# A change to a kernel

A Trainium2 kernel in raw Bass. Each change is traced through the code before it is run; then its result is given, and at the end why.

## The inputs

The reference program's inputs, by name, type and shape:

~~~text
x: float32 [3327, 256]
adj: float32 [3327, 3327]
L0_gnn_W: float32 [256, 256]
L0_gnn_a: float32 [512, 1]
L0_gnn_wtrans: float32 [512, 256]
L1_gnn_W: float32 [256, 256]
L1_gnn_b: float32 [256]
L2_gnn_weight: float32 [256, 256]
L3_gnn_t: float32 [1]
L3_gnn_weight: float32 [256, 256]
~~~

## The kernel

This version passes the check below. Parts that the changes do not touch are left out, as marked.

~~~python
from contextlib import ExitStack
import numpy as np
import concourse.bass as bass
from concourse import mybir
P = 128
F32 = mybir.dt.float32
F16 = mybir.dt.float16
F8 = mybir.dt.float8e4
U8 = mybir.dt.uint8
I32 = mybir.dt.int32
ALU = mybir.AluOpType
ACT = mybir.ActivationFunctionType
AX = mybir.AxisListType
N, F = 3327, 256
TILES = -(-N // P)
NP = TILES * P
PAIRS = TILES // 2
FB = F // P
# ... lines 19 to 25 left out
def general_program(nc, io, prefix="g_"):
    adj, adj_t, w_att_t, a_vec, wtrans, w1, b1, w2_t, t3, w3, out = (
        io[n] for n in ("adj", "adj_t", "w_att_t", "a_vec", "wtrans", "w1", "b1", "w2_t", "t3", "w3", "out"))
    with ExitStack() as ctx:
        def sb(name, shape, dt=F32):
            return ctx.enter_context(nc.sbuf_tensor(prefix + name, shape, dt))
        def ps(name):
            return ctx.enter_context(nc.psum_tensor(prefix + name, [P, 512], F32))
        def sem(name):
            return ctx.enter_context(nc.semaphore(prefix + name))
        xs = sb("xs", [P, TILES, F])
        h = sb("h", [P, TILES, F])
        ident = sb("ident", [P, P])
        ones = sb("ones", [P, P])
        w_att_sb = sb("w_att_sb", [P, FB, F])
        a_sb = sb("a_sb", [P, 2, FB])
# ... lines 42 to 46 left out
        wa = sb("wa", [P, 2, F])
        s_col = sb("s_col", [P, TILES])
        t_nodes = sb("t_nodes", [P, TILES])
# ... lines 50 to 55 left out
        rstd = sb("rstd", [P, TILES])
# ... lines 57 to 67 left out
        yt_sb = sb("yt_sb", [P, 2 * F])
# ... lines 69 to 72 left out
        ep = [ps(f"ep{i}") for i in range(2)]
# ... lines 74 to 76 left out
        wa_done = sem("wa_done")
# ... lines 78 to 133 left out
                    def step(inst, n):
                        inst.then_inc(lv, 1)
                        v.wait_ge(lv, n + 1)
                        return n + 1
# ... lines 138 to 216 left out
        elu = sem("elu")
        NG = len(GROUPS)
        VT = 17
        with nc.Block() as block:
# ... lines 221 to 236 left out
                        def step(inst, n):
                            inst.then_inc(vq, 1)
                            v.wait_ge(vq, base + n)
# ... lines 240 to 291 left out
            def _(pe):
                pe.nop().then_inc(tpd, 1)
                pe.nop().then_inc(ypd, 1)
                with pe.Fori(0, PAIRS) as k:
                    for p in range(2):
# ... lines 297 to 313 left out
                        for c in range(2 * FB):
                            tr = pe.transpose(ep[0][:, c * P:(c + 1) * P], y_sb[:, c * P:(c + 1) * P], ident[:])
                        tr.then_inc(epd, 1)
                        pe.wait_ge(epc, t + 1)
                        for c in range(2 * FB):
                            mm = pe.matmul(op[0][:, 0:F], yt_sb[:, c * P:(c + 1) * P], wtrans_sb[:, c, :],
                                           start=(c == 0), stop=(c == 2 * FB - 1))
                        mm.then_inc(opd, 1)
        def graph_layer(layer):
# ... lines 323 to 330 left out
            with nc.Block() as block:
# ... lines 332 to 339 left out
                def _(pe):
                    for p in range(2):
                        pe.nop().then_inc(y_done[p], 1)
                    with pe.Fori(0, PAIRS) as k:
                        for p in range(2):
# ... lines 345 to 347 left out
                            for j in range(TILES):
                                mm = pe.matmul(yp[p][:, 0:F], abuf[:, p, j * P:(j + 1) * P], h[:, j, :],
# ... lines 350 to 352 left out
                            for c in range(FB):
                                tr = pe.transpose(ep[p][:, c * P:(c + 1) * P], y_sb[:, p * F + c * P:p * F + (c + 1) * P], ident[:])
                            tr.then_inc(zt_done, 1)
                            pe.wait_ge(zt_here, t + 1)
                            for c in range(FB):
                                mm = pe.matmul(op[p][:, 0:F], yt_sb[:, p * F + c * P:p * F + (c + 1) * P], w_sb[layer][:, c, :],
# ... lines 359 to 401 left out
        with nc.Block() as block:
            @block.sync
            def _(sp):
                full = (TILES - 1) * P
                sp.dma_start(out[0:full, :].rearrange("(t p) f -> p t f", p=P), xs[:, 0:TILES - 1, :]).then_inc(stored, 16)
                sp.dma_start(out[full:N, :], xs[0:N - full, TILES - 1, :]).then_inc(stored, 16)
                sp.wait_ge(stored, 32)
def fast_program(nc, io, general, prefix="f_"):
    with ExitStack() as ctx:
        def sb(name, shape, dt=F32):
            return ctx.enter_context(nc.sbuf_tensor(prefix + name, shape, dt))
        def sem(name):
            return ctx.enter_context(nc.semaphore(prefix + name))
        HALF = TILES // 2
        HW = HALF * P
        UB = 4
        xs = sb("xs", [P, TILES, F])
        ident = sb("ident", [P, P])
        ones = sb("ones", [P, P])
        w_att_sb = sb("w_att_sb", [P, FB, F])
        a_sb = sb("a_sb", [P, 2, FB])
        wtrans_sb = sb("wtrans_sb", [P, 2 * FB, F])
        w_sb = {l: sb(f"w{l}_sb", [P, FB, F]) for l in (1, 2, 3)}
        b_row = sb("b_row", [P, F])
        t_col = sb("t_col", [P, 1])
# ... lines 427 to 440 stand in the diff
        t_nodes = sb("t_nodes", [P, TILES])
        s_rows = sb("s_rows", [TILES, P])
        ext = sb("ext", [P, 2])
# ... lines 444 to 450 left out
        neg_mean = sb("neg_mean", [P, TILES])
# ... lines 452 to 454 left out
        dinv, rstd = root[:, 0, :], root[:, 1, :]
# ... lines 456 to 458 left out
        bad = sb("bad", [P, 2 * TILES])
        flags = sb("flags", [P, 4])
        ubuf = sb("ubuf", [P, UB, F])
# ... lines 462 to 465 left out
        tb = sb("tb", [P, 2 * F])
        y_sb = sb("y_sb", [P, 2, 2 * F])
        quad = y_sb[:].rearrange("p r (b f) -> p (r b) f", b=2)
        yt_sb = sb("yt_sb", [P, 2 * F])
        ex = sb("ex", [P, F])
        w_res = sb("w_res", [P, F])
# ... lines 472 to 479 left out
        bank_a = [ps(f"bank_a{p}") for p in range(2)]
        bank_b = [ps(f"bank_b{p}") for p in range(2)]
        bank_c = [ps(f"bank_c{p}") for p in range(2)]
        ep, op = ps("ep"), ps("op")
# ... lines 484 to 489 left out
        w_here = sem("w_here")
# ... lines 491 to 494 left out
        wa_done = sem("wa_done")
        mean_done = sem("mean_done")
        cen = sem("cen")
# ... lines 498 to 503 stand in the diff
        s_stored = sem("s_stored")
        extd = sem("extd")
        expd = sem("expd")
        xlo = sem("xlo")
        xhi = sem("xhi")
        ud = sem("ud")
        adj_here = [sem(f"adj_here{i}") for i in range(2)]
        s_here = [sem(f"s_here{i}") for i in range(2)]
        cast_done = sem("cast_done")
        check_done = sem("check_done")
        a8_stored = [sem(f"a8_stored{i}") for i in range(2)]
        score_done = sem("score_done")
        masks_done = sem("masks_done")
        main_done = sem("main_done")
# ... lines 518 to 545 left out
        vp = sem("vp")
# ... lines 547 to 551 left out
        XCH = [(0, 6), (6, 14), (14, 20), (20, 26)]
        X1_RUNS = [(0, 10), (10, 14), (14, TILES - 2), (TILES - 2, TILES - 1), (TILES - 1, TILES)]
        LN0 = [(0, XCH[2][1]), (XCH[2][1], TILES)]
        LN1 = [(0, TILES - 2), (TILES - 2, TILES - 1), (TILES - 1, TILES)]
# ... lines 556 to 561 stand in the diff
                pair(k, False)
        with nc.Block() as block:
            @block.sync
            def _(sp):
                def wait(signal, value):
                    sp.wait_ge(signal, value)
                    if not isinstance(value, int):
                        sp.sem_inc(waited, 1)
                for c, (j0, j1) in enumerate(XCH):
                    sp.dma_start(xs[:, j0:j1, :], io["x"][:, j0:j1, :]).then_inc(x_here[c], 16)
                def load_half(t, hf):
                    sp.dma_start(adj32[:, hf, :], adj_t[bass.ds(t * P, P), hf * HW:(hf + 1) * HW])\
                      .then_inc(adj_here[hf], 16)
                def load_s(t, p):
                    sp.dma_start(s_tile[:, p, :], s_dram[bass.ds(t, 1), :].broadcast_to([P, P])).then_inc(s_here[p], 16)
                def pair(k, first):
                    for p in range(2):
                        t = 2 * k + p
                        for hf in range(2):
                            if not (first and p == 0):
                                wait(cast_done, 2 * t + hf - 1)
                                wait(check_done, 2 * t + hf - 1)
                            load_half(t, hf)
                        if first and p == 0:
                            wait(st_done, 2)
                            sp.dma_start(s_dram, s_rows[:]).then_inc(s_stored, 16)
                            wait(s_stored, 16)
                        if not first:
                            wait(score_done, 2 * t - 2)
                        load_s(t, p)
                        if not (first and p == 0):
                            wait(cast_done, 2 * t)
                            sp.dma_start(a8_dram[bass.ds(t - 1, 1), :, :].rearrange("a p c -> p (a c)"),
                                         a8[:, 1 - p, :].bitcast(U8)).then_inc(a8_stored[1 - p], 16)
                in_pairs(sp, pair)
                wait(cast_done, 2 * TILES)
                sp.dma_start(a8_dram[TILES - 1], a8[:, 1, :].bitcast(U8)).then_inc(a8_stored[1], 16)
# ... lines 599 to 631 left out
                for p in range(2):
                    wait(stored[p], 16 * PAIRS)
            @block.gpsimd
            def _(g):
                g.memset(minus_half[:], -0.5).then_inc(always, 1)
                g.wait_ge(always, 1)
                def inverse_root(lo, hi, which, turn):
                    g.wait_ge(ln, turn)
                    g.tensor_tensor(root[:, which, lo:hi], base[:, which, lo:hi], minus_half[:, which, lo:hi], ALU.pow)\
# ... lines 641 to 646 stand in the diff
                    for side in range(2):
                        g.tensor_tensor(xh[1, 0][:, bass.ds(j, 1), side * F:(side + 1) * F], ubuf[:, p:p + 1, :],
                                        colx[:, 1, side:side + 1, bass.ds(j, 1)].broadcast_to([P, 1, F]), ALU.mult)\
                         .then_inc(xhp, 1)
                with g.Fori(0, UB_ROUNDS) as k:
# ... lines 652 to 670 left out
            def _(a):
                def settle():
                    a.sem_inc(waited, 1)
                a.dma_start(w_att_sb[:], io["w_att_t"].rearrange("(c p) f -> p c f", p=P)).then_inc(w_here, 16)
                a.dma_start(a_sb[:], io["a_vec"].rearrange("p (s c) -> p s c", s=2)).then_inc(w_here, 16)
                a.dma_start(ident[:], io["ident"]).then_inc(w_here, 16)
                a.dma_start(wtrans_sb[:], io["wtrans"].rearrange("(c p) f -> p c f", p=P)).then_inc(late_here, 16)
                for layer, w in ((1, "w1"), (2, "w2_t"), (3, "w3")):
                    a.dma_start(w_sb[layer][:], io[w].rearrange("(c p) f -> p c f", p=P)).then_inc(late_here, 16)
                a.dma_start(b_row[:], io["b1"].rearrange("(a f) -> a f", a=1).broadcast_to([P, F])).then_inc(late_here, 16)
                a.dma_start(t_col[:], io["t3"].rearrange("(a f) -> a f", a=1).broadcast_to([P, 1])).then_inc(late_here, 16)
                def cast(t, p, pair_k, first):
                    for hf in range(2):
                        a.wait_ge(adj_here[hf], 16 * t + 16)
                        if hf == 0 and not first:
                            a.wait_ge(a8_stored[p], 16 * pair_k)
                            a.wait_ge(masks_done, 4 * t - 4)
                        settle()
# ... lines 689 to 705 stand in the diff
                        a.activation(xh[0, 0][:, bass.ds(j, 1), s * F:(s + 1) * F], ubuf[:, p:p + 1, :], ACT.Copy,
                                     scale=colx[:, 0, s, bass.ds(j, 1)]).then_inc(xhi, 1)
                a.wait_ge(expd, 2)
# ... lines 709 to 712 left out
                def x0_step(j, p):
                    a.wait_ge(xlo, 4 * (j - UB) + 4)
# ... lines 715 to 722 left out
                x0_high(TILES - 1, (TILES - 1) % UB)
                a.wait_ge(extd, 3)
                a.activation(fac[:].rearrange("p t g -> p g t"), farg[:], ACT.Exp).then_inc(expd, 1)
# ... lines 726 to 734 stand in the diff
                    a.wait_ge(small, A_STEPS * t + A_STEPS)
# ... lines 736 to 754 stand in the diff
                        a.wait_ge(scale_done, 1 + max(0, run - 2))
                    for j in range(lo, hi + 1):
                        if j < hi:
# ... lines 758 to 762 left out
                        if j > lo:
                            b = j - 1
                            a.wait_ge(ud, TILES + b + 1)
                            a.wait_ge(freed, b + 1)
# ... lines 767 to 778 left out
                for layer in L:
                    def product(t, p):
                        a.wait_ge(mm_done[layer], t + 1)
                        if layer == 2:
                            a.activation(y_sb[:, p, 0:F], bank_a[p][:, 0:F], ACT.Copy).then_inc(z_done[2], 1)
# ... lines 784 to 787 left out
                    def turned(t):
                        a.wait_ge(zt_psum[layer], t + 1)
                        a.activation(yt_sb[:, 0:F], ep[:, 0:F], ACT.Copy).then_inc(zt_done[layer], 1)
                    def pair(k, first):
                        for p in range(2):
                            t = 2 * k + p
                            if not (first and p == 0):
                                turned(t - 1)
                            product(t, p)
# ... lines 797 to 799 left out
            def _(pe):
                def settle():
                    pe.sem_inc(waited, 1)
                pe.wait_ge(vp, 1)
                with pe.Fori(0, 12):
                    for _ in range(2):
                        pe.matmul(bank_b[0][:, 0:P], ones[:], ones[:], start=True, stop=True)
                pe.wait_ge(w_here, 48)
                for f in range(FB):
                    for c in range(FB):
# ... lines 810 to 835 stand in the diff
                pe.matmul(op[:, 0:2 * P], ones[:], y_sb[:, 0, 0:2 * P], start=True, stop=True).then_inc(extd, 1)
                def turn(t, p, done, ready, blocks, per=1):
                    pe.wait_ge(ready, per * t + per)
                    for c in range(blocks):
                        tr = pe.transpose(ep[:, c * P:(c + 1) * P], y_sb[:, p, c * P:(c + 1) * P], ident[:])
                    tr.then_inc(done, 1)
                def project(t, w, blocks, turned, done):
                    pe.wait_ge(turned, t + 1)
                    for c in range(blocks):
                        mm = pe.matmul(op[:, 0:F], yt_sb[:, c * P:(c + 1) * P], w[:, c, :],
                                       start=(c == 0), stop=(c == blocks - 1))
                    mm.then_inc(done, 1)
                def attention_epilogue(t, p, part, first=False):
                    if part == 0:
                        turn(t, p, yt_psum, y_done, 2 * FB, 2)
                    else:
                        if first:
                            pe.wait_ge(late_here, 16 * 6)
                        else:
# ... lines 855 to 887 stand in the diff
                    if part == 0:
                        turn(t, p, zt_psum[layer], z_done[layer], FB)
                    else:
                        if first and layer == 1:
                            pe.wait_ge(x_done, TILES)
                        elif first:
# ... lines 894 to 897 left out
                for layer in L:
# ... lines 899 to 903 left out
                    def tile(q, p, r, n):
# ... lines 905 to 909 left out
                        for j in range(TILES):
                            if j in (10, 20):
                                layer_epilogue(layer, t - 1, 1 - p, (10, 20).index(j))
                            mm = block(j, p, r)
                        mm.then_inc(mm_done[layer], 1)
                    at = {(0, 18): 0, (1, 4): 1} if layer < 3 else {(0, 12): 0, (0, 22): 1}
# ... lines 916 to 937 left out
                    if layer == 1:
                        pe.wait_ge(flagd, 1)
                        pe.matmul(bank_c[0][:, 0:1], ones[:], flags[:, 3:4], start=True, stop=True).then_inc(flagd, 1)
# ... lines 941 to 945 left out
            def _(v):
                def settle():
                    v.sem_inc(waited, 1)
                v.memset(ones[:], 1.0).then_inc(vp, 1)
                v.memset(dcol[:], 1.0).then_inc(vp, 1)
                def chain(sem, n):
                    count = [n]
                    def step(inst):
                        inst.then_inc(sem, 1)
                        count[0] += 1
                        v.wait_ge(sem, count[0])
                    return step
                def means(step, lo, hi):
                    step(v.tensor_tensor(mean[:, lo:hi], stats[:, lo:hi, 1], stats[:, lo:hi, 4], ALU.add))
                    step(v.tensor_scalar(neg_mean[:, lo:hi], mean[:, lo:hi], -0.5, None, ALU.mult))
                def variances(step, lo, hi):
                    far, var = apart[:, lo:hi], base[:, 1, lo:hi]
                    step(v.tensor_tensor(far, stats[:, lo:hi, 1], stats[:, lo:hi, 4], ALU.subtract))
                    step(v.scalar_tensor_tensor(far, far, 0.25, far, ALU.mult, ALU.mult))
# ... lines 965 to 975 stand in the diff
                    for j in range(j0, j1):
                        v.bn_stats(stats[:, j, :], xs[:, j, :]).then_inc(vst, 1)
                    v.wait_ge(vst, j1)
# ... lines 979 to 1000 stand in the diff
                step(v.tensor_scalar(y_sb[:, 0, P:2 * P], ident[:], ext[:, 1:2], None, ALU.mult))
                v.wait_ge(extd, 1)
                step(v.tensor_reduce(ext[:, 0:1], op[:, 0:P], AX.X, ALU.max))
                step(v.tensor_reduce(ext[:, 1:2], op[:, P:2 * P], AX.X, ALU.min))
                for g, rate in enumerate((1.0, ALPHA)):
                    step(v.tensor_scalar(colx[:, g, 0, :], t_nodes[:], ext[:, 0:1], rate, ALU.subtract, ALU.mult))
                    last = v.tensor_scalar(colx[:, g, 1, :], t_nodes[:], ext[:, 1:2], -rate, ALU.subtract, ALU.mult)
                    if g == 0:
                        step(last)
                last.then_inc(extd, 1)
# ... lines 1011 to 1013 left out
                v.wait_ge(vp, WA_COPIED)
                step(v.tensor_copy(dcol[:, :, :, 0:2], cview))
                step(v.tensor_tensor(dcol[:, :, :, 2:4], cview, dcol[:, :, :, 0:2], ALU.subtract))
# ... lines 1017 to 1049 stand in the diff
                            v.wait_ge((xhi, xhp)[g], 2 * j + side + 1)
                            cols = slice(side * F, (side + 1) * F)
                            v.scalar_tensor_tensor(xh[g, 1][:, bass.ds(j, 1), cols], ubuf[:, p:p + 1, :],
                                                   colx[:, g, side, bass.ds(j, 1)], xh[g, 0][:, bass.ds(j, 1), cols],
                                                   ALU.mult, ALU.subtract).then_inc(xlo, 1)
                with v.Fori(0, UB_ROUNDS) as k:
# ... lines 1056 to 1066 left out
                v.tensor_scalar(farg[:, 3, :], farg[:, 3, :], SPREAD - 1.0, None, ALU.min).then_inc(extd, 1)
                v.wait_ge(late_here, 96)
                v.wait_ge(xlo, 4 * TILES)
# ... lines 1070 to 1077 left out
                def combine(t, p):
                    n = A_STEPS * t
                    v.wait_ge(main_done, t + 1)
                    cs = csb[:]
                    v.tensor_copy(cs, bank_c[p][:, 0:10].rearrange("p (g c) -> p g c", g=2)).then_inc(small, 1)
                    v.wait_ge(small, n + 1)
                    v.tensor_tensor(dsum[:].rearrange("p (g s) -> p g s", g=2), csb[:, :, 0:2], csb[:, :, 2:4], ALU.add).then_inc(small, 1)
                    v.tensor_tensor(rowsum[:, bass.ds(t, 1)], csb[:, 0, 4:5], csb[:, 1, 4:5], ALU.add).then_inc(small, 1)
                    v.wait_ge(small, n + 2)
                    f = fac[:, bass.ds(t, 1), :].rearrange("p a g -> p (a g)")
                    v.tensor_tensor(dsum[:], dsum[:], f, ALU.mult).then_inc(small, 1)
                    v.wait_ge(small, n + 4)
                    v.scalar_tensor_tensor(den[:], dsum[:, 0:2], TINY, dsum[:, 2:4], ALU.max, ALU.add).then_inc(small, 1)
                    v.wait_ge(small, n + 5)
                    v.reciprocal(den[:], den[:]).then_inc(small, 1)
                    v.wait_ge(small, n + 6)
                    v.tensor_tensor(rfac[:, p, :].rearrange("p (g s) -> p g s", g=2), f.rearrange("p (g s) -> p g s", g=2),
                                    den[:].rearrange("p (a s) -> p a s", a=1).broadcast_to([P, 2, 2]), ALU.mult).then_inc(small, 1)
                    v.wait_ge(small, n + 7)
                    for s in range(2):
                        v.wait_ge(tb_done, 2 * t + s + 1)
                        cols = slice(s * F, (s + 1) * F)
                        v.scalar_tensor_tensor(y_sb[:, p, cols], bank_a[p][:, cols], rfac[:, p, s:s + 1], tb[:, cols],
                                               ALU.mult, ALU.add).then_inc(y_done, 1)
                def elu(t):
                    xt = xs[:, bass.ds(t, 1), :].rearrange("p a f -> p (a f)")
                    v.wait_ge(ex_done, t + 1)
                    v.scalar_tensor_tensor(w_res[:], op[:, 0:F], 0.0, xt, ALU.max, ALU.add).then_inc(xc, 1)
                    v.tensor_scalar(ex[:], ex[:], 1.0, -1.0, ALU.min, ALU.add).then_inc(xc, 1)
                    v.wait_ge(xc, 3 * t + 2)
                    v.tensor_tensor(xt, ex[:], w_res[:], ALU.add).then_inc(x_done, 1)
# ... lines 1109 to 1123 stand in the diff
                    means(ln_step, lo, hi)
                    ln_step(v.tensor_scalar(base[:, 0, lo:hi], rowsum[:, lo:hi], 1.0, None, ALU.max))
                    ln_step(v.tensor_scalar(has_one[:, lo:hi], rowsum[:, lo:hi], 0.0, 1.0 / SCALE, ALU.is_gt, ALU.mult))
                    variances(ln_step, lo, hi)
                def row_scales(run):
                    lo, hi = LN1[run]
# ... lines 1130 to 1134 left out
                def low1(lo, hi):
                    for j in range(lo, hi):
                        v.wait_ge(xhi, 2 * TILES + j + 1)
                        v.scalar_tensor_tensor(x_layer[1][:, j:j + 1, F:2 * F], ubuf[:, j % UB:j % UB + 1, :],
# ... lines 1139 to 1151 stand in the diff
                combine(TILES - 2, 0)
                row_scales(0)
                low1(0, X1_RUNS[1][1])
                elu(TILES - 2)
# ... lines 1156 to 1166 left out
                v.tensor_reduce(flags[:, 0:1], bad[:], AX.X, ALU.add).then_inc(flc, 1)
                v.tensor_scalar(farg[:, 0, :], rowsum[:], 0.0, None, ALU.is_le).then_inc(flc, 1)
                v.tensor_scalar(flags[:, 2:3], ext[:, 0:1], ext[:, 1:2], SPREAD - 2.0, ALU.subtract, ALU.is_gt).then_inc(flc, 1)
# ... lines 1170 to 1173 left out
                v.nop().then_inc(flagd, 1)
                for layer in L:
                    def product(t, p):
# ... lines 1177 to 1182 left out
                        else:
                            hi = x_layer[3][:, bass.ds(t, 1), 0:F].rearrange("p a f -> p (a f)")
                            lo = x_layer[3][:, bass.ds(t, 1), F:2 * F].rearrange("p a f -> p (a f)")
                            v.scalar_tensor_tensor(z, y, t_scaled[:], tl, ALU.mult, ALU.add).then_inc(zc[3], 1)
                            v.wait_ge(zc[3], 2 * t + 1)
                            v.scalar_tensor_tensor(z, hi, omt_scaled[:], z, ALU.mult, ALU.add).then_inc(zc[3], 1)
# ... lines 1189 to 1231 left out
                    def pair(k, first):
                        for p in range(2):
                            t = 2 * k + p
                            if layer != 2:
                                product(t, p)
                            if not (first and p == 0):
                                update(t - 1, 1 - p, k if p else k - 1, first)
                            if layer == 2 and not first:
                                norm(t - 2, p)
# ... lines 1241 to 1282 left out
~~~

## The check

Each version is built for the chip and then run in the instruction-level simulator with its race detector on. The run must end, and the outputs must be finite and agree with the reference within bounds. A version can fail by a data race, a semaphore race, a deadlock, NaN or inf, wrong values, a read of memory that it has not written, or a refusal by the build. The simulator fills memory that was never written with NaN and refuses most reads of bytes that still belong to an earlier tile.

## Change 1, to the kernel above

~~~diff
--- before.py
+++ after.py
@@ -427,14 +427,17 @@
         t_scaled = sb("t_scaled", [P, 1])
         omt_scaled = sb("omt_scaled", [P, 1])
         wa = sb("wa", [P, FB, 2])
+        dots = sb("dots", [P, TILES, 2])
         xh = {(g, part): sb(f"x{g}_{part}", [P, TILES, 2 * F], F16) for g in range(2) for part in range(2)}
         x_layer = {1: xh[0, 0], 2: xh[0, 1], 3: xh[1, 0]}
+        first_scores = xh[1, 1][:].rearrange("p j c -> p (j c)").bitcast(F32).rearrange("p (q c) -> p q c", q=4)
         dcol = sb("dcol", [P, TILES, 2, 5], F16)
         adj32 = sb("adj32", [P, 2, HW])
         a8 = sb("a8", [P, 2, NP], F8)
         a8_pair = adj32[:].rearrange("p r c -> p (r c)").bitcast(F8).rearrange("p (r w c) -> p r w c", r=2, w=2)
         above = sb("above", [P, 2, NP], F8)
         below = sb("below", [P, 2, NP], F8)
+        wa_rows = above[:].rearrange("p r c -> p (r c)").bitcast(F32)[:, 0:2 * F].rearrange("p (s f) -> p s f", s=2)
         score = sb("score", [P, HW])
         s_tile = sb("s_tile", [P, 2, P])
         s_col = sb("s_col", [P, TILES])
@@ -498,6 +501,10 @@
         turned_x = sem("turned_x")
         copied_x = sem("copied_x")
         dot = sem("dot")
+        dve_dot = sem("dve_dot")
+        rep_done = sem("rep_done")
+        half_main = sem("half_main")
+        pool_score = sem("pool_score")
         freed = sem("freed")
         dotd = sem("dotd")
         st_done = sem("st_done")
@@ -556,6 +563,15 @@
         A_STEPS = 7
         UB_ROUNDS = TILES // UB
         WA_COPIED = 3
+        PE_PAIRS = [0, 1, 3, 4, 7, 8, 10]
+        DVE_PAIRS = [m for m in range(PAIRS) if m not in PE_PAIRS]
+        def pair_slots(m):
+            buffer, n = (quad, PE_PAIRS.index(m)) if m in PE_PAIRS else (ubuf[:], DVE_PAIRS.index(m))
+            return buffer[:, 2 * (n % 2):2 * (n % 2) + 2, :]
+        def add_scores(eng, o, p, hf):
+            tj = t_nodes[:, hf * HALF:(hf + 1) * HALF].rearrange("p (j a) -> p j a", a=1).broadcast_to([P, HALF, P])
+            si = s_tile[:, p:p + 1, :].broadcast_to([P, HALF, P])
+            return eng.tensor_tensor(o.rearrange("p (j i) -> p j i", j=HALF), tj, si, ALU.add)
         def in_pairs(eng, pair):
             pair(0, True)
             with eng.Fori(1, PAIRS) as k:
@@ -641,6 +657,11 @@
                      .then_inc(powd, 1)
                 for n, (lo, hi) in enumerate(LN0):
                     inverse_root(lo, hi, slice(1, 2), n + 1)
+                g.wait_ge(extd, 2)
+                for t in range(2):
+                    g.wait_ge(s_here[t], 16)
+                    for hf in range(2):
+                        add_scores(g, first_scores[:, 2 * t + hf, :], t, hf).then_inc(pool_score, 1)
                 def x0_block(j, p):
                     g.wait_ge(ud, j + 1)
                     g.sem_inc(waited, 1)
@@ -689,17 +710,36 @@
                         a.activation(a8[:, p, hf * HW:(hf + 1) * HW], adj32[:, hf, :], ACT.Copy, saturate=False).then_inc(cast_done, 1)
                 def centre(block, p, done):
                     a.activation(ubuf[:, p:p + 1, :], xs[:, block, :], ACT.Relu, bias=neg_mean[:, block]).then_inc(done, 1)
+                def copy_turned(m):
+                    if m in PE_PAIRS:
+                        n = PE_PAIRS.index(m)
+                        a.wait_ge(turned_x, n + 1)
+                        if n >= 2:
+                            a.wait_ge(dot, n - 1)
+                        a.activation((tb, yt_sb)[n % 2][:], (ep, bank_a[0])[n % 2][:], ACT.Copy).then_inc(copied_x, 1)
                 for c, (j0, j1) in enumerate(XCH):
                     a.wait_ge(mean_done, c + 1)
-                    for j in range(j0, j1):
-                        if j >= 4 and j % 2 == 0:
-                            a.wait_ge(turned_x, j // 2 - 1)
-                        a.activation(quad[:, j % 4, :], xs[:, j, :], ACT.Relu, bias=neg_mean[:, j:j + 1]).then_inc(cen, 1)
+                    for m in range(j0 // 2, j1 // 2):
+                        if m in PE_PAIRS[2:]:
+                            a.wait_ge(turned_x, PE_PAIRS.index(m) - 1)
+                        if m in DVE_PAIRS[2:]:
+                            a.wait_ge(dve_dot, 4 * DVE_PAIRS.index(m) - 4)
+                        for b in range(2):
+                            j = 2 * m + b
+                            a.activation(pair_slots(m)[:, b, :], xs[:, j, :], ACT.Relu, bias=neg_mean[:, j:j + 1])\
+                             .then_inc(cen, 1)
+                        if m > j0 // 2:
+                            copy_turned(m - 1)
+                    copy_turned(j1 // 2 - 1)
+                    if c == 0:
+                        a.wait_ge(wa_done, 2)
+                        a.activation(wa_rows.rearrange("p s f -> p (s f)"), bank_b[0][:], ACT.Copy).then_inc(wa_done, 1)
                 a.wait_ge(st_done, 1)
                 a.activation(s_rows[:], ep[0:TILES, 0:P], ACT.Copy).then_inc(st_done, 1)
                 cast(0, 0, 0, True)
                 a.wait_ge(extd, 2)
                 a.activation(colf[:], colx[:], ACT.Exp).then_inc(expd, 1)
+                cast(1, 1, 0, True)
                 def x0_high(j, p):
                     a.wait_ge(ud, j + 1)
                     for s in range(2):
@@ -726,9 +766,9 @@
                 def turn_copy(t):
                     a.wait_ge(yt_psum, t + 1)
                     a.activation(yt_sb[:], ep[:], ACT.Copy).then_inc(yt_done, 1)
-                def elu_exp(t, first=False):
+                def elu_exp(t):
                     a.wait_ge(o_done, t + 1)
-                    if not first:
+                    if not isinstance(t, int) or t > 0:
                         a.wait_ge(x_done, t)
                     a.activation(ex[:], op[:, 0:F], ACT.Exp).then_inc(ex_done, 1)
                 def below_part(t, p):
@@ -736,19 +776,14 @@
                     for s in range(2):
                         a.activation(tb[:, s * F:(s + 1) * F], bank_b[p][:, s * F:(s + 1) * F], ACT.Copy,
                                      scale=rfac[:, p, 2 + s:3 + s]).then_inc(tb_done, 1)
-                def pair(k, first):
+                below_part(0, 0)
+                with a.Fori(1, PAIRS) as k:
                     for p in range(2):
                         t = 2 * k + p
-                        if not (first and p == 0):
-                            cast(t, p, k, first)
-                        if not first:
-                            turn_copy(t - 2)
-                            elu_exp(t - 2, False)
-                        if not (first and p == 0):
-                            below_part(t - 1, 1 - p)
-                pair(0, True)
-                with a.Fori(1, PAIRS) as k:
-                    pair(k, False)
+                        cast(t, p, k, False)
+                        turn_copy(t - 2)
+                        elu_exp(t - 2)
+                        below_part(t - 1, 1 - p)
                 def x1_run(run):
                     lo, hi = X1_RUNS[run]
                     if run in (0, 3, 4):
@@ -810,26 +845,38 @@
                         mm = pe.matmul(bank_c[0][:, 2 * f:2 * f + 2], w_att_sb[:, c, f * P:(f + 1) * P], a_sb[:, :, c],
                                        start=(c == 0), stop=(c == FB - 1))
                 mm.then_inc(wa_done, 1)
-                for m in range(PAIRS + 1):
-                    if m < PAIRS:
-                        pe.wait_ge(cen, 2 * m + 2)
-                        if m >= 2:
-                            pe.wait_ge(copied_x, m - 1)
-                        for c in range(2 * FB):
-                            tr = pe.transpose((ep, bank_a[0])[m % 2][:, c * P:(c + 1) * P],
-                                              quad[:, (2 * m + c // FB) % 4, c % FB * P:(c % FB + 1) * P], ident[:])
-                        tr.then_inc(turned_x, 1)
-                    if m == 0:
-                        pe.wait_ge(vp, WA_COPIED)
-                    else:
-                        pe.wait_ge(copied_x, m)
-                        for b in range(2):
-                            for c in range(FB):
-                                n = b * FB + c
-                                mm = pe.matmul(op[:, 4 * m - 4 + 2 * b:4 * m - 2 + 2 * b],
-                                               (tb, yt_sb)[(m - 1) % 2][:, n * P:(n + 1) * P], wa[:, c, :],
-                                               start=(c == 0), stop=(c == FB - 1))
-                        mm.then_inc(dot, 1)
+                def turn_pair(n):
+                    m = PE_PAIRS[n]
+                    pe.wait_ge(cen, 2 * m + 2)
+                    if n >= 2:
+                        pe.wait_ge(copied_x, n - 1)
+                    for c in range(2 * FB):
+                        tr = pe.transpose((ep, bank_a[0])[n % 2][:, c * P:(c + 1) * P],
+                                          pair_slots(m)[:, c // FB, c % FB * P:(c % FB + 1) * P], ident[:])
+                    tr.then_inc(turned_x, 1)
+                def multiply_pair(n):
+                    m = PE_PAIRS[n]
+                    pe.wait_ge(copied_x, n + 1)
+                    for b in range(2):
+                        j = 2 * m + b
+                        for c in range(FB):
+                            at = (b * FB + c) * P
+                            mm = pe.matmul(op[:, 2 * j:2 * j + 2], (tb, yt_sb)[n % 2][:, at:at + P], wa[:, c, :],
+                                           start=(c == 0), stop=(c == FB - 1))
+                    mm.then_inc(dot, 1)
+                turn_pair(0)
+                pe.wait_ge(rep_done, 4)
+                rep = score[:, 0:2 * FB * P].rearrange("p (s c m) -> p s c m", s=2, c=FB)
+                for s in range(2):
+                    for c in range(FB):
+                        mm = pe.matmul(bank_b[0][:, s * F:(s + 1) * F], rep[:, s, c, :], w_att_sb[:, c, :],
+                                       start=(c == 0), stop=(c == FB - 1))
+                mm.then_inc(wa_done, 1)
+                pe.wait_ge(vp, WA_COPIED)
+                for n in range(1, len(PE_PAIRS)):
+                    turn_pair(n)
+                    multiply_pair(n - 1)
+                multiply_pair(len(PE_PAIRS) - 1)
                 pe.wait_ge(dotd, 1)
                 pe.transpose(ep[0:TILES, 0:P], s_col[:], ident[:]).then_inc(st_done, 1)
                 pe.wait_ge(dotd, 6)
@@ -855,33 +902,45 @@
                             pe.wait_ge(xc, 3 * t - 1)
                             pe.wait_ge(ex_done, t)
                         project(t, wtrans_sb, 2 * FB, yt_done, o_done)
-                def main(t, p, k, first, last=False):
+                def main_block(p, j, last=False):
+                    lo, hi = j * P, (j + 1) * P
+                    for g, (mask, bank) in enumerate(((above, bank_a[p]), (below, bank_b[p]))):
+                        mm = pe.matmul(bank[:], mask[:, p, lo:hi], xh[g, 0][:, j, :], start=(j == 0), stop=False)
+                        if last and g == 0:
+                            mm.then_inc(freed, 1)
+                        pe.matmul(bank[:], mask[:, p, lo:hi], xh[g, 1][:, j, :], start=False, stop=(j == TILES - 1))
+                        mm = pe.matmul(bank_c[p][:, 5 * g:5 * g + 5], mask[:, p, lo:hi], dcol[:, j, g, :],
+                                       start=(j == 0 and g == 0), stop=(j == TILES - 1), skip_group_check=True)
+                    return mm
+                def main(t, p, epilogues, last=False):
                     for j in range(TILES):
                         if j % HALF == 0:
                             pe.wait_ge(masks_done, 4 * t + 2 * (j // HALF) + 2)
-                            if j == 0 and not first:
+                            if j == 0:
                                 pe.wait_ge(y_done, 2 * t - 2)
                             settle()
-                        if first and p == 0:
-                            pe.wait_ge(xlo, 4 * j + 4)
-                        if not (first and p == 0) and j in (8, 14):
-                            attention_epilogue(t - 1, 1 - p, (8, 14).index(j), first and p == 1)
-                        lo, hi = j * P, (j + 1) * P
-                        for g, (mask, bank) in enumerate(((above, bank_a[p]), (below, bank_b[p]))):
-                            mm = pe.matmul(bank[:], mask[:, p, lo:hi], xh[g, 0][:, j, :], start=(j == 0), stop=False)
-                            if last and g == 0:
-                                mm.then_inc(freed, 1)
-                            pe.matmul(bank[:], mask[:, p, lo:hi], xh[g, 1][:, j, :], start=False, stop=(j == TILES - 1))
-                            mm = pe.matmul(bank_c[p][:, 5 * g:5 * g + 5], mask[:, p, lo:hi], dcol[:, j, g, :],
-                                           start=(j == 0 and g == 0), stop=(j == TILES - 1), skip_group_check=True)
+                        if j in epilogues:
+                            back, part, first = epilogues[j]
+                            attention_epilogue(t - back, p if back == 2 else 1 - p, part, first)
+                        mm = main_block(p, j, last)
                     mm.then_inc(main_done, 1)
+                pe.wait_ge(masks_done, 8)
+                for j in range(TILES):
+                    pe.wait_ge(xlo, 4 * j + 4)
+                    for p in range(2):
+                        mm = main_block(p, j)
+                        if j == TILES - 1:
+                            mm.then_inc(main_done, 1)
+                        elif j == HALF - 1 and p == 0:
+                            mm.then_inc(half_main, 1)
+                main(2, 0, {4: (2, 0, False), 9: (2, 1, True), 16: (1, 0, False), 21: (1, 1, False)})
+                steady = {8: (1, 0, False), 14: (1, 1, False)}
+                main(3, 1, steady)
+                with pe.Fori(2, PAIRS - 1) as k:
+                    for p in range(2):
+                        main(2 * k + p, p, steady)
                 for p in range(2):
-                    main(p, p, 0, True)
-                with pe.Fori(1, PAIRS - 1) as k:
-                    for p in range(2):
-                        main(2 * k + p, p, k, False)
-                for p in range(2):
-                    main(TILES - 2 + p, p, PAIRS - 1, False, p == 1)
+                    main(TILES - 2 + p, p, steady, p == 1)
                 def last_epilogue(part):
                     attention_epilogue(TILES - 1, 1, part)
                 def layer_epilogue(layer, t, p, part, first=False):
@@ -965,11 +1024,16 @@
                     step(v.tensor_tensor(var, stats[:, lo:hi, 2], stats[:, lo:hi, 5], ALU.add))
                     step(v.scalar_tensor_tensor(var, var, 1.0 / F, far, ALU.mult, ALU.add))
                     v.tensor_scalar(var, var, EPS, None, ALU.add).then_inc(ln, 1)
-                def copy_turned(m):
-                    v.wait_ge(turned_x, m + 1)
-                    if m >= 2:
-                        v.wait_ge(dot, m - 1)
-                    v.tensor_copy((tb, yt_sb)[m % 2][:], (ep, bank_a[0])[m % 2][:]).then_inc(copied_x, 1)
+                def dot_products(m):
+                    for b in range(2):
+                        v.wait_ge(cen, 2 * m + b + 1)
+                        for s in range(2):
+                            n = 4 * DVE_PAIRS.index(m) + 2 * b + s
+                            if n >= 2:
+                                v.wait_ge(dve_dot, n - 1)
+                            v.scalar_tensor_tensor((ex, w_res)[s][:], pair_slots(m)[:, b, :], 1.0, wa_rows[:, s, :],
+                                                   ALU.mult, ALU.mult, accum_out=dots[:, 2 * m + b, s:s + 1])\
+                             .then_inc(dve_dot, 1)
                 stat_step = chain(vs, 0)
                 for c, (j0, j1) in enumerate(XCH):
                     v.wait_ge(x_here[c], 16)
@@ -979,22 +1043,34 @@
                     means(stat_step, j0, j1)
                     v.nop().then_inc(mean_done, 1)
                     if c == 0:
+                        v.wait_ge(w_here, 48)
+                        v.wait_ge(vp, 1)
+                        rep = score[:, 0:2 * FB * P].rearrange("p (s c m) -> p s c m", s=2, c=FB)
+                        for s in range(2):
+                            for f in range(FB):
+                                v.tensor_scalar(rep[:, s, f, :], ones[:], a_sb[:, s, f:f + 1], None, ALU.mult)\
+                                 .then_inc(rep_done, 1)
                         v.wait_ge(wa_done, 1)
                         v.tensor_copy(wa[:], bank_c[0][:, 0:2 * FB].rearrange("p (c s) -> p c s", s=2)).then_inc(vp, 1)
-                    else:
-                        p0, p1 = XCH[c - 1]
-                        for m in range(p0 // 2, p1 // 2):
-                            copy_turned(m)
+                    if c == 1:
+                        v.wait_ge(wa_done, 3)
                     if c >= 2:
                         variances(stat_step, *LN0[c - 2])
-                for m in range(XCH[-1][0] // 2, PAIRS):
-                    copy_turned(m)
-                v.wait_ge(dot, PAIRS)
+                    for m in DVE_PAIRS:
+                        if c > 0 and XCH[c - 1][0] <= 2 * m < XCH[c - 1][1]:
+                            dot_products(m)
+                for m in DVE_PAIRS:
+                    if 2 * m >= XCH[-1][0]:
+                        dot_products(m)
+                v.wait_ge(dot, len(PE_PAIRS))
+                for m in PE_PAIRS:
+                    v.tensor_copy(dots[:, 2 * m:2 * m + 2, :], op[:, 4 * m:4 * m + 4].rearrange("p (j s) -> p j s", s=2))\
+                     .then_inc(dve_dot, 1)
+                v.wait_ge(dve_dot, 4 * len(DVE_PAIRS) + len(PE_PAIRS))
                 v.wait_ge(powd, 2)
-                dots = op[:, 0:2 * TILES].rearrange("p (j s) -> p s j", s=2)
-                v.tensor_tensor(s_col[:], dots[:, 0, :], rstd, ALU.mult).then_inc(dotd, 1)
+                v.tensor_tensor(s_col[:], dots[:, :, 0], rstd, ALU.mult).then_inc(dotd, 1)
                 step = chain(dotd, 1)
-                step(v.tensor_tensor(t_nodes[:], dots[:, 1, :], rstd, ALU.mult))
+                step(v.tensor_tensor(t_nodes[:], dots[:, :, 1], rstd, ALU.mult))
                 step(v.tensor_reduce(ext[:, 0:1], t_nodes[:], AX.X, ALU.max))
                 step(v.tensor_reduce(ext[:, 1:2], t_nodes[:], AX.X, ALU.min))
                 step(v.tensor_scalar(y_sb[:, 0, 0:P], ident[:], ext[:, 0:1], None, ALU.mult))
@@ -1017,33 +1093,45 @@
                 step(v.tensor_tensor(colx[:].rearrange("p g s t -> p (g s) t"), colx[:].rearrange("p g s t -> p (g s) t"),
                                      rstd.rearrange("p (a t) -> p a t", a=1).broadcast_to([P, 4, TILES]), ALU.mult))
                 v.nop().then_inc(expd, 1)
-                def prepare(t, p, k, first):
+                def split_adj(t, p, hf, scores):
+                    part = slice(hf * HW, (hf + 1) * HW)
+                    v.scalar_tensor_tensor(above[:, p, part], scores, 0.0, a8[:, p, part], ALU.is_gt, ALU.mult,
+                                           saturate=False).then_inc(masks_done, 1)
+                    v.scalar_tensor_tensor(below[:, p, part], scores, 0.0, a8[:, p, part], ALU.is_le, ALU.mult,
+                                           saturate=False).then_inc(masks_done, 1)
+                def check_adj(q, hf):
+                    a32 = adj32[:, hf, :]
+                    v.scalar_tensor_tensor(score[:], a32, 0.0, a32, ALU.is_gt, ALU.not_equal,
+                                           accum_out=bad[:, bass.ds(q, 1)]).then_inc(check_done, 1)
+                def prepare(t, p, k, hf, masks_free=None):
+                    q = 2 * t + hf
+                    v.wait_ge(adj_here[hf], 16 * t + 16)
+                    v.wait_ge(masks_done, 2 * q)
+                    check_adj(q, hf)
+                    v.wait_ge(check_done, q + 1)
+                    if hf == 0:
+                        v.wait_ge(s_here[p], 16 * k + 16)
+                    add_scores(v, score[:], p, hf).then_inc(score_done, 1)
+                    v.wait_ge(score_done, q + 1)
+                    v.wait_ge(cast_done, q + 1)
+                    if masks_free:
+                        v.wait_ge(*masks_free)
+                    elif hf == 0:
+                        v.wait_ge(main_done, t - 1)
+                    settle()
+                    split_adj(t, p, hf, score[:])
+                for t in range(2):
                     for hf in range(2):
                         q = 2 * t + hf
                         v.wait_ge(adj_here[hf], 16 * t + 16)
-                        if not (first and p == 0 and hf == 0):
-                            v.wait_ge(masks_done, 2 * q)
-                        a32 = adj32[:, hf, :]
-                        v.scalar_tensor_tensor(score[:], a32, 0.0, a32, ALU.is_gt, ALU.not_equal,
-                                               accum_out=bad[:, bass.ds(q, 1)]).then_inc(check_done, 1)
-                        v.wait_ge(check_done, q + 1)
-                        if hf == 0:
-                            v.wait_ge(s_here[p], 16 * k + 16)
-                        tj = t_nodes[:, hf * HALF:(hf + 1) * HALF].rearrange("p (j a) -> p j a", a=1).broadcast_to([P, HALF, P])
-                        si = s_tile[:, p:p + 1, :].broadcast_to([P, HALF, P])
-                        v.tensor_tensor(score[:].rearrange("p (j i) -> p j i", j=HALF), tj, si, ALU.add)\
-                         .then_inc(score_done, 1)
-                        v.wait_ge(score_done, q + 1)
+                        if q:
+                            v.wait_ge(check_done, q)
+                        check_adj(q, hf)
+                        v.wait_ge(pool_score, q + 1)
+                        v.nop().then_inc(score_done, 1)
                         v.wait_ge(cast_done, q + 1)
-                        if hf == 0 and not first:
-                            v.wait_ge(main_done, t - 1)
-                        settle()
-                        part = slice(hf * HW, (hf + 1) * HW)
-                        v.scalar_tensor_tensor(above[:, p, part], score[:], 0.0, a8[:, p, part], ALU.is_gt, ALU.mult,
-                                               saturate=False).then_inc(masks_done, 1)
-                        v.scalar_tensor_tensor(below[:, p, part], score[:], 0.0, a8[:, p, part], ALU.is_le, ALU.mult,
-                                               saturate=False).then_inc(masks_done, 1)
-                prepare(0, 0, 0, True)
+                        split_adj(t, t, hf, first_scores[:, q, :])
+                v.wait_ge(masks_done, 8)
                 def low_parts(j, p):
                     for g in range(2):
                         for side in range(2):
@@ -1109,15 +1197,6 @@
                     v.wait_ge(x_done, t + 1)
                     settle()
                     v.bn_stats(stats[:, bass.ds(t, 1), :], xs[:, bass.ds(t, 1), :]).then_inc(xc, 1)
-                def pair(k, first):
-                    for p in range(2):
-                        t = 2 * k + p
-                        if not (first and p == 0):
-                            prepare(t, p, k, first)
-                        if not first:
-                            elu(t - 2)
-                        if not (first and p == 0):
-                            combine(t - 1, 1 - p)
                 ln_step = chain(lnv, 0)
                 def row_sizes(run):
                     lo, hi = LN1[run]
@@ -1139,13 +1218,19 @@
                                                colx[:, 0, 0, j:j + 1], x_layer[1][:, j:j + 1, 0:F],
                                                ALU.mult, ALU.subtract).then_inc(x_ready[1], 1)
                 v.wait_ge(expd, 3)
-                pair(0, True)
+                v.wait_ge(check_done, 4)
+                prepare(2, 0, 1, 0, (half_main, 1))
+                combine(0, 0)
+                def steady(t, p, k):
+                    prepare(t, p, k, 1)
+                    elu(t - 2)
+                    combine(t - 1, 1 - p)
+                    prepare(t + 1, 1 - p, k if p == 0 else k + 1, 0)
                 with v.Fori(1, PAIRS - 1) as k:
-                    pair(k, False)
-                prepare(TILES - 2, 0, PAIRS - 1, False)
-                elu(TILES - 4)
-                combine(TILES - 3, 1)
-                prepare(TILES - 1, 1, PAIRS - 1, False)
+                    for p in range(2):
+                        steady(2 * k + p, p, k)
+                steady(TILES - 2, 0, PAIRS - 1)
+                prepare(TILES - 1, 1, PAIRS - 1, 1)
                 elu(TILES - 3)
                 v.wait_ge(xc, 3 * (TILES - 2))
                 row_sizes(0)
~~~

### Trace

1. The diff, hunk by hunk.
- SBUF: new `dots`. `first_scores` is a view of `xh[1, 1]` and `wa_rows` a view of `above`.
- Semaphores: new `dve_dot`, `rep_done`, `half_main`, `pool_score`.
- Helpers: `PE_PAIRS`, `DVE_PAIRS`, `pair_slots`, `add_scores`.
- GpSimd: four score adds into `first_scores`, incrementing `pool_score`.
- ACT, first phase: centring splits between `quad` and `ubuf`, ACT takes over `copy_turned` and the `bank_b[0]` to `wa_rows` copy, and `cast(1, 1, 0, True)` moves early.
- ACT, attention: `elu_exp` loses its flag. `below_part(0, 0)` now stands before a loop over k from 1.
- PE, first phase: seven pairs, plus a replicated product in `bank_b[0]`.
- PE, attention: tiles 0 and 1 interleave, `half_main` is incremented, and epilogues move.
- DVE, first phase: dot products with `accum_out`, `rep` built in `score`, PSUM dots copied to `dots`.
- DVE, masks: `prepare` works per half, and tiles 0 and 1 use `first_scores`.
- DVE, attention: `prepare(2, 0, 1, 0, (half_main, 1))` precedes `combine(0, 0)`, followed by `steady`.

2. Do the views fit? TILES=26, HW=1664, NP=3328. `xh[1, 1]` holds 26*512*2 = 26624 bytes = 6656 fp32 = 4*1664, so `q=4` fits. `above` holds 6656 bytes and `wa_rows` needs 2048. `rep` takes 512 of the 1664 columns of `score`. All fit.

3. Are slots recycled safely? DVE_PAIRS = 2, 5, 6, 9, 11, 12. First: pairs 2 and 5 need no wait. Middle: pair 6 (index 2) reuses pair 2's slots after `dve_dot` 4, which is pair 2's four products. Last: pair 12 (index 5) waits for 16, covering indices 0 to 3, and its slots were index 3's. On the PE side, pair 3 (index 2) waits `turned_x` 1 and pair 10 (index 6) waits 5, each covering the earlier user. The outputs `ex` and `w_res` alternate, and product n waits for `dve_dot` n-1, so product n-2 is finished. These close.

4. Can the first phase lock? In chunk 1 ACT waits for `dve_dot` 4 at pair 6. DVE processes pair 2 after its chunk 1 statistics and `v.wait_ge(wa_done, 3)`. The third `wa_done` is ACT's copy at the end of chunk 0, after PE's second. PE's second needs `rep_done` 4, which DVE issues in chunk 0 after `w_here` 48. ACT's `copy_turned(0)` needs PE `turn_pair(0)`, which precedes PE's `rep_done` wait. No cycle here.

5. Is `wa_rows` written before it is read, and free when masks overwrite it? ACT writes it before `wa_done` 3, DVE reads it after. DVE waits `dve_dot` 24+7 = 31 before the scores, well before the first `split_adj`. The `rep` bytes in `score` are released by the same `wa_done` 3 before `check_adj`. The Trainium skill's VectorE page warns that same-engine reads after writes need a semaphore; these waits supply it. `op` is read by DVE only after `dot` 7, and PE writes it next only after `dotd` waits. Closed.

6. Tiles 0 and 1. GpSimd waits `extd` 2, by which time DVE has stepped past `t_nodes`, and `s_here[t]` 16. Its operands are all SBUF, as the PSUM rules require of GpSimd. DVE waits `pool_score` q+1 and `cast_done` q+1. `cast(0...)` brings `cast_done` to 2 and the early `cast(1...)` to 4. For q=2 sync needs `cast_done` 1 and `check_done` 1 before reloading half 0, and DVE has issued check 0 by then. q=3 is met likewise. `masks_done` reaches 8, and `low_parts` writes `xh[1, 1]` only after `v.wait_ge(masks_done, 8)`. Closed.

7. Tile 2 on DVE. After `expd` 3 and `check_done` 4, `prepare(2, 0, 1, 0, (half_main, 1))` has q = 4. It waits `adj_here[0]` 48; sync gives that after `cast_done` 3 and `check_done` 3. It issues check 5, waits `s_here[0]` 32 (sync needs `score_done` 2, available), and adds the scores. Then comes `v.wait_ge(cast_done, q + 1)`, that is `cast_done` >= 5. Who supplies the fifth cast?

8. ACT after the early casts: the Exp work and x0 steps, then `below_part(0, 0)`, and only then `with a.Fori(1, PAIRS) as k:` whose first line is `cast(t, p, k, False)` with t=2. That cast is the one giving `cast_done` 5 and 6. `below_part(0, 0)` starts with `a.wait_ge(small, A_STEPS * t + A_STEPS)`, so small >= 7.

9. Who raises `small` to 7? `combine(0, 0)` on DVE: cs 1, dsum 2, rowsum 3, product 4, den 5, reciprocal 6, rfac 7. Its own waits `n + 1` to `n + 7` with n=0 fit a count starting at zero. On DVE `combine(0, 0)` stands after `prepare(2, 0, 1, 0, ...)`.

10. Could another cast fill the gap? Some ACT lines before this point are left out, but they are unchanged. Sync's last wait on `cast_done`, 2*TILES = 52, equals 26 tiles times two from `cast(0)`, `cast(1)` and the loop for t=2 to 25. The earlier code cast tile 1 and then ran `below_part(0, 0)`, while DVE ran `combine(0, 0)` right after tile 1's `prepare`. So DVE waits for ACT's fifth cast, ACT waits for `small` 7, and DVE would give that only after its wait. The cycle is closed.

11. Is `half_main` a way out? PE gives it after 13 blocks of tile 0, given `xlo`, but its wait stands after the `cast_done` wait. PE can finish tiles 0 and 1; neither stuck engine is helped by that.

12. Do later iterations lock too? In `steady(2)`, `combine(1)` precedes `prepare(3, ..., 0)`, while ACT does `below_part(1)` before `cast(3)`. That order agrees; only the prologue is inverted.

13. Weighing: the first phase and the score views close on their waits. The prologue cycle between `cast_done` 5 and `small` 7 is independent of timing and comes before any output. The forecast is a hang on every schedule, with DVE at `cast_done` and ACT at `small`.

Verdict before the run: it deadlocks (chance of passing: 4 in 100).

### Result

The version deadlocked.

~~~text
DeadlockException: Deadlock detected!
simulate(): machine quiescent with 10 timeline(s) still parked — deadlock:
  Core 0: DVE waits for ACT, ACT waits for DVE.
  The program has branches, so an instruction said to be still to come may never run.
  Core 0: DVE is stuck at I-4043 (EventSemaphore, just before kernel.py:1098): f_cast_done (Sem134) is 4 and must be >= 5. ACT I-868 (Activation, kernel.py:710) would add 1, but comes 8 instructions after I-845, where ACT is stuck; 3 more instructions would add to it.
  Core 0: ACT is stuck at I-845 (Activation, kernel.py:777): f_small (Sem141) is 0 and must be >= 7. DVE I-4047 (TensorCopy, kernel.py:1170) would add 1, but comes 3 instructions after I-4043, where DVE is stuck; 41 more instructions would add to it.
  Core 0: PL is stuck at I-495 (TensorTensor, kernel.py:656): f_ln (Sem108) is 2 and must be >= 3. DVE I-4404 (TensorScalarPtr, kernel.py:1026) would add 1, but comes 158 instructions after I-4043, where DVE is stuck; 2 more instructions would add to it.
  Core 0: SP is stuck at I-123 (EventSemaphore, just before kernel.py:589): f_cast_done (Sem134) is 4 and must be >= 5. ACT I-868 (Activation, kernel.py:710) would 
~~~

## Trying a fix

Steps 7 to 10 found it: DVE holds at `f_cast_done` 4 of 5, ACT at `f_small` 0 of 7. The cut message agrees. A repair needs `cast(2, ...)` before `below_part(0, 0)` on ACT; moving `combine(0, 0)` up instead would lose the early `half_main` prepare.

~~~diff
--- before.py
+++ after.py
@@ -777,12 +777,16 @@
                         a.activation(tb[:, s * F:(s + 1) * F], bank_b[p][:, s * F:(s + 1) * F], ACT.Copy,
                                      scale=rfac[:, p, 2 + s:3 + s]).then_inc(tb_done, 1)
-                below_part(0, 0)
-                with a.Fori(1, PAIRS) as k:
-                    for p in range(2):
-                        t = 2 * k + p
-                        cast(t, p, k, False)
-                        turn_copy(t - 2)
-                        elu_exp(t - 2)
-                        below_part(t - 1, 1 - p)
+                def steady(t, p, k):
+                    cast(t, p, k, False)
+                    if isinstance(t, int) and t == 2:
+                        below_part(0, 0)
+                    turn_copy(t - 2)
+                    elu_exp(t - 2)
+                    below_part(t - 1, 1 - p)
+                for p in range(2):
+                    steady(2 + p, p, 1)
+                with a.Fori(2, PAIRS) as k:
+                    for p in range(2):
+                        steady(2 * k + p, p, k)
                 def x1_run(run):
                     lo, hi = X1_RUNS[run]
~~~

`cast(2, 0, 1, False)` needs only `masks_done` 4, `a8_stored[0]` 16 and the tile 2 loads, all available before `combine(0, 0)`. It supplies `cast_done` 5 and 6, so DVE reaches `combine(0, 0)` and ACT then gets `small` 7. Peeling k=1 keeps 52 casts and 26 below parts. The remaining risk is a race or lock in the rearranged PE epilogues that the hang hid; their printed waits close, so passing is likely. Chance of passing: 82 in 100.

The patched version passed the check.

The run confirms the cure: ACT and DVE get past the prologue and the outputs agree; the patched version was not run on a chip. The change's early prepare stays. ACT casts both halves of tile 2 before `below_part(0, 0)`, though only the first is needed there. In the forecast, "26 below parts" rests on left-out lines: the printed calls are 25, for tiles 0 to 24, and a call for tile 25 would have to stand in lines that are not printed.

## Why change 1 failed

A wait can be met only if enough increments to reach its count do not stand, in program order, behind waits that need the first one met, directly or through other engines. The Trainium skill's PSUM page gives ScalarE and VectorE strict FIFO queues, and its page on debugging hangs names unsatisfiable semaphore waits as a cause. Before the change, ACT issued each cast ahead of the `below_part` whose `combine` followed, on DVE, the `prepare` that waits for that cast. A chip would hang too (not run).

The trace in hindsight. The forecast was right. Step 10 decided it, joining steps 7, 8 and 9. Step 10 leaned on left-out ACT lines; the message settles that doubt, since ACT's next increment of `f_cast_done`, I-868, comes 8 instructions after I-845, where ACT is stuck. `f_small` at 0 confirms step 9's start from zero. The run reached the attention prologue, so step 4's finding of no cycle in the first phase holds for that run. Step 12's claim that later iterations agree was not reached by the failing run; the patched version keeps that order in the loop and passes.

To carry over. When a wait on one engine is moved ahead of increments that another engine waits for, check that no increment the moved wait needs stands behind a wait for those increments, directly or through a third engine. Do this in the prologue as well as in the loop.
